# A change to a kernel

A Trainium2 kernel in raw Bass. Each change is traced through the code before it is run; then its result is given, and at the end why.

## The inputs

The reference program's inputs, by name, type and shape:

~~~text
x: float32 [1250, 1024]
src: int32 [21250]
dst: int32 [21250]
edge_weight: float32 [21250]
L0_gnn_bias: float32 [1024]
L0_ffn_enc_W: float32 [1024, 256]
L0_ffn_enc_b: float32 [256]
L0_ffn_s2c_W: float32 [256, 64]
L0_ffn_s2c_b: float32 [64]
L0_ffn_rW1: float32 [64, 64]
L0_ffn_rb1: float32 [64]
L0_ffn_rW2: float32 [64, 8]
L0_ffn_rb2: float32 [8]
L0_ffn_We1: float32 [8, 64, 128]
L0_ffn_be1: float32 [8, 128]
L0_ffn_We2: float32 [8, 128, 64]
L0_ffn_be2: float32 [8, 64]
L0_ffn_c2s_W: float32 [64, 256]
L0_ffn_c2s_b: float32 [256]
L0_ffn_dec_W: float32 [256, 1024]
L0_ffn_dec_b: float32 [1024]
L0_ffn_ln_g: float32 [1024]
L0_ffn_ln_b: float32 [1024]
L1_gnn_W: float32 [1024, 1024]
L1_gnn_b: float32 [1024]
L1_ffn_w_gate: float32 [384, 1024]
L1_ffn_w_up: float32 [384, 1024]
L1_ffn_w_down: float32 [1024, 384]
~~~

## The kernel

This version passes the check below. Parts that the changes do not touch are left out, as marked.

~~~python
from contextlib import ExitStack
import concourse.bass as bass
import numpy as np
from concourse import mybir
F32 = mybir.dt.float32
F32R = mybir.dt.float32r
BF16 = mybir.dt.bfloat16
F16 = mybir.dt.float16
I16 = mybir.dt.int16
U32 = mybir.dt.uint32
I32 = mybir.dt.int32
ALU = mybir.AluOpType
# ... lines 13 to 19 left out
TILES = N // P
PAIRS = TILES // 2
ET = E // P
EH = ET // 2
# ... lines 24 to 33 left out
QI = 384
QC = QI // 128
PAIR = 2 * P
# ... lines 37 to 62 left out
def build_matrices(nc, src, dst, weight, x, X, ident, WT, ct_dram, deg, dinv, deg_dram):
    with ExitStack() as ctx:
# ... lines 65 to 104 left out
        def chunk_pairs(eng, body):
            with eng.Fori(0, WCH // 2) as g:
# ... lines 107 to 146 left out
        def _(pool):
            pool.memset(ident[:, :], 0.0).then_inc(pool_link, 1)
            pool.wait_ge(pool_link, 1)
            pool.affine_select(out=ident[:, :], in_=ident[:, :], compare_op=ALU.not_equal, fill=1.0, base=0,
# ... lines 151 to 158 left out
            with pool.Fori(0, WCH // 2) as g:
# ... lines 160 to 170 left out
        def _(dve):
# ... lines 172 to 231 left out
            def one_hots_of(b):
# ... lines 233 to 236 left out
                with dve.Fori(lo + 2, hi - 2) as t:
# ... lines 238 to 246 left out
            with dve.Fori(0, WCH // 2) as g:
# ... lines 248 to 257 left out
        def _(pe):
# ... lines 259 to 261 left out
            for free in (block_copied, evacuated, w_split):
                pe.sem_inc(free, 2)
            for free in ct_out:
                pe.sem_inc(free, 16)
# ... lines 266 to 269 left out
            for k in range(3):
                for h in range(2):
                    at = (2 * k + h) * EH
                    ins = pe.transpose(TP[0][0:P, at:at + EH], rows[:, k, h], ident[0:EH, 0:EH])
# ... lines 274 to 280 left out
            def products(out, slot, start=False, stop=False):
                lhs = left[:, slot, :].rearrange("p a d -> p (a d)")
                for at in range(0, N, 512):
                    size = min(512, N - at)
                    ins = pe.matmul(out[:, at:at + size], lhs,
                                    right[:, slot, at:at + size].rearrange("p a d -> p (a d)"), start=start, stop=stop)
                return ins
            def build(g, k):
# ... lines 289 to 292 left out
                products(out, slice(0, 1), start=True)
                products(out, slice(1, 2)).then_inc(front_free, 1)
                width = min(WIN, N - WIN * b) if isinstance(b, int) else WIN
                pe.matmul(out[:, bass.ds(WIN * b, width)], eye[:, :], eye[:, 0:width], start=False, stop=False)
                with pe.Fori(lo + 2, hi - 2):
                    n = pe.snap(used, min_val=0, max_val=BLOCKS * ET)
                    pe.wait_ge(middle_ready, n + 1)
                    products(out, bass.ds(n % MIDDLE + ENDS, 1)).then_inc(middle_free, 1)
                    pe.reg_add(used, used, 1)
                pe.wait_ge(back_ready, b + 1)
                products(out, slice(2, 3))
                products(out, slice(3, 4), stop=True).then_inc(back_free, 1)
# ... lines 305 to 327 left out
        def _(act):
# ... lines 329 to 334 left out
                    act.wait_ge(moved[1][q], 64 * g + 64)
                elif k >= 4:
                    act.wait_ge(moved[0][q], 64 * g + (64 if not last_pair else 16))
                act.activation(block_out[:, q], B[k % 2][:, 0:N], ACT.Identity,
                               accum_out=degrees[:, bass.ds(b, 1)]).then_inc(block_copied, 1)
            def evacuate(g, par):
                act.wait_ge(ct_out[par], 16 * g + 16)
                for k in range(3):
                    j, m = 4 * k, min(4, TILES - 4 * k)
                    act.wait_ge(turned, 6 * g + 3 * par + k + 7)
                    act.activation(ct_stage[:, par, j:j + m, :],
                                   TP[(k + par) % 2][0:P, 0:128 * m].rearrange("p (j d) -> p j d", j=m),
                                   ACT.Identity).then_inc(evacuated, 1)
                wait_at(act, evacuated, 6 * g + 3 * par + 5)
                act.dma_start(ct_dram[:, bass.ds(2 * g + par, 1), :],
                              ct_stage[:, par, :, :].rearrange("p (a j) d -> p a (j d)", a=1)).then_inc(ct_out[par], 16)
            def round_weights(g, par):
                c = 2 * g + par
                wait_at(act, w_summed, c + 1)
                act.activation(WT[0][:, bass.ds(c, 1), :].rearrange("p a d -> p (a d)"), parts[:, par, 0], ACT.Identity
                               ).then_inc(w_high, 1)
            def body(g, with_w, last):
                for k in (2, 3, 4, 5):
                    copy(g, k, last)
                evacuate(g, 0)
                if with_w:
                    round_weights(g, 0)
                for k in (6, 7) + (() if last else (8, 9)):
                    copy(g, k, last)
                evacuate(g, 1)
                if with_w:
                    round_weights(g, 1)
            copy(0, 0)
            copy(0, 1)
            chunk_pairs(act, body)
            act.wait_ge(x_in, 16 * TILES)
            for sem in ct_out:
                act.wait_ge(sem, 16 * (CHUNKS // 2) + 16)
def wait_at(eng, sem, value):
    eng.wait_ge(sem, value)
    if not isinstance(value, int):
        eng.nop(nofuse=True)
class Steps:
    def __init__(self, eng, sem, base):
        self.eng, self.sem, self.base, self.n = eng, sem, base, 0
    def __call__(self, ins):
# ... lines 381 to 386 stand in the diff
    (bias0, enc_W, enc_b, s2c_W, s2c_b, rW1, rb1, rW2, rb2, We1, be1, We2, be2, c2s_W, c2s_b,
     dec_W, dec_b, ln_g, ln_b) = weights
    with ExitStack() as ctx:
        encW = sb(nc, ctx, "encW", [128, KD, H1])
        decW = sb(nc, ctx, "decW", [128, 2, D])
        s2cW = sb(nc, ctx, "s2cW", [128, 2, M1])
        rW1s = sb(nc, ctx, "rW1s", [M1, M1])
        rW2s = sb(nc, ctx, "rW2s", [M1, EX])
        We1s = sb(nc, ctx, "We1s", [M1, EX, 128])
        We2s = sb(nc, ctx, "We2s", [128, EX, M1])
        c2sW = sb(nc, ctx, "c2sW", [M1, H1])
        encb = sb(nc, ctx, "encb", [128, 2])
        s2cb = sb(nc, ctx, "s2cb", [M1, 1])
        rb1s = sb(nc, ctx, "rb1s", [M1, 1])
        be1s = sb(nc, ctx, "be1s", [128, EX])
        c2sb = sb(nc, ctx, "c2sb", [128, 2])
        rb2r = sb(nc, ctx, "rb2r", [P, EX])
        be2r = sb(nc, ctx, "be2r", [P, EX * M1])
        bias0r = sb(nc, ctx, "bias0r", [P, D])
        decbr = sb(nc, ctx, "decbr", [P, D])
        lngr = sb(nc, ctx, "lngr", [P, D])
        lnbr = sb(nc, ctx, "lnbr", [P, D])
        xn1 = sb(nc, ctx, "xn1", [P, 2, D])
        xn2 = sb(nc, ctx, "xn2", [P, 2, D])
        xT1 = [sb(nc, ctx, n, [128, KD, PAIR], F32R) for n in ("xT1_high", "xT1_low")]
        xT2 = sb(nc, ctx, "xT2", [128, KD, PAIR])
        flatT = sb(nc, ctx, "flatT", [128, 2, PAIR])
        contT = sb(nc, ctx, "contT", [M1, PAIR])
        routT = sb(nc, ctx, "routT", [M1, PAIR])
        hT = sb(nc, ctx, "hT", [128, EX, PAIR])
        logits = sb(nc, ctx, "logits", [P, 2, EX])
        top8 = sb(nc, ctx, "top8", [P, 2, EX])
        top_i = sb(nc, ctx, "top_i", [P, 2, EX], U32)
        top_f = sb(nc, ctx, "top_f", [P, 2, EX])
        lead = sb(nc, ctx, "lead", [P, 2, 2])
        share = sb(nc, ctx, "share", [P, 2, 2])
        iota8i = sb(nc, ctx, "iota8i", [P, EX], I32)
        iota8 = sb(nc, ctx, "iota8", [P, EX])
        first = sb(nc, ctx, "first_gate", [P, 2, EX])
        gates = sb(nc, ctx, "gates", [P, 2, EX])
        moe = sb(nc, ctx, "moe", [P, 2, M1])
        dec = sb(nc, ctx, "dec", [P, 2, D])
        mixed, moeT, spikT = dec[:, :, 0:EX * M1], contT, flatT
        stats = sb(nc, ctx, "stats", [P, 4, 2, 2, 6])
        mv = sb(nc, ctx, "mv", [P, 4, 2, 2])
        veps = sb(nc, ctx, "veps", [P, 4, 2])
        rstd = sb(nc, ctx, "rstd", [P, 4, 2])
        mhalf = sb(nc, ctx, "mhalf2", [P, 2])
        deg_most = sb(nc, ctx, "deg_most", [P, TILES])
        most = sb(nc, ctx, "most_parts", [1, 1])
        nmean = sb(nc, ctx, "nmean", [P, 2])
        spare = sb(nc, ctx, "spare", [1, 2])
        TR = [psum(nc, ctx, f"TR{i}", [128, 512]) for i in range(2)]
        Y = [psum(nc, ctx, f"Y{i}", [128, 512]) for i in range(2)]
        DP = [psum(nc, ctx, f"DP{i}", [128, 512]) for i in range(2)]
        F = [psum(nc, ctx, f"F{i}", [128, 512]) for i in range(2)]
        (w_in, consts, tr_ready, y_ready, y_free, f_ready, lead_ready, share_ready, moe_ready,
         dec_ready, dec_free, dec_done, x_biased, x_shifted, scaled, pool_steps,
         steps_first, steps_loop, steps_last, deg_found, parts_steps, rows_in) = sems(
            nc, ctx, "w_in", "consts", "tr_ready", "y_ready", "y_free", "f_ready", "lead_ready",
            "share_ready", "moe_ready", "dec_ready", "dec_free", "dec_done", "x_biased", "x_shifted", "scaled", "pool_steps", "steps_first", "steps_loop", "steps_last",
            "deg_found", "parts_steps", "rows_in")
        f_done = sems(nc, ctx, "f_done0", "f_done1")
        xn1_high = sems(nc, ctx, "xn1_high")[0]
        tr_free = sems(nc, ctx, "xn1_turned", "xn2_turned")
        xn_ready = sems(nc, ctx, "xn1_ready", "xn2_ready")
        var_ready = sems(nc, ctx, *(f"var_ready{k}" for k in range(1, 5)))
        rstd_ready = sems(nc, ctx, *(f"rstd_ready{k}" for k in range(1, 5)))
        LAST = PAIRS - 1
        LOADS = 17
        def pairs(eng, prologue, body):
            prologue()
            with eng.Fori(0, LAST - 1) as p:
# ... lines 460 to 467 stand in the diff
        @block.sync
        def _(sp):
            loads = []
            def load(tile, ap, slow=False, sem=w_in):
                loads.append(1)
                sp.dma_start(tile, ap, allow_slow_non_contiguous=slow).then_inc(sem, 16)
            def row(v, n):
                return v.rearrange("(a n) -> a n", a=1).broadcast_to([P, n])
            load(bias0r[:, :], row(bias0, D), sem=rows_in)
            load(lnbr[:, :], row(ln_b, D), sem=rows_in)
            load(encW[:, :, :], enc_W.rearrange("(k p) m -> p k m", p=128))
            load(encb[:, :], enc_b.rearrange("(c p) -> p c", p=128), True)
            load(s2cW[:, :, :], s2c_W.rearrange("(k p) m -> p k m", p=128))
            load(s2cb[:, :], s2c_b.rearrange("(p a) -> p a", a=1), True)
            load(rW1s[:, :], rW1)
            load(rb1s[:, :], rb1.rearrange("(p a) -> p a", a=1), True)
            load(rW2s[:, :], rW2)
            load(rb2r[:, :], row(rb2, EX))
            load(We1s[:, :, :], We1.rearrange("e m h -> m e h"))
            load(be1s[:, :], be1.rearrange("e h -> h e"), True)
            load(We2s[:, :, :], We2.rearrange("e h m -> h e m"))
            load(be2r[:, :], row(be2.rearrange("e m -> (e m)"), EX * M1))
            load(c2sW[:, :], c2s_W)
            load(c2sb[:, :], c2s_b.rearrange("(c p) -> p c", p=128), True)
            load(decW[:, :, :], dec_W.rearrange("(k p) d -> p k d", p=128))
            load(decbr[:, :], row(dec_b, D))
            load(lngr[:, :], row(ln_g, D))
            assert len(loads) == LOADS + 2
            sp.wait_ge(rows_in, 32)
            sp.wait_ge(w_in, 16 * LOADS)
        @block.tensor
        def _(pe):
            for free, n in ((y_free, 2), (dec_free, 2), (f_done[0], 1), (f_done[1], 1), (f_ready, 12)):
                pe.sem_inc(free, n)
            def turn(p, k, banks=range(4)):
                xn = (xn1, xn2)[k - 1]
                wait_at(pe, xn_ready[k - 1], p + 1)
                for j in banks:
                    if j >= 2:
                        wait_at(pe, tr_free[k - 1], 4 * p + j - 1)
                    elif k == 2:
                        wait_at(pe, tr_free[0], 4 * p + j + 3)
                    elif not is_first(p):
                        wait_at(pe, tr_free[1], 4 * p + j - 1)
                    for c in range(2):
                        for s in range(2):
                            at, f = PAIR * c + P * s, 128 * (2 * j + c)
                            ins = pe.transpose(TR[j % 2][:, at:at + P], xn[:, s, f:f + 128], ident[0:P, 0:P])
# ... lines 516 to 607 left out
        def _(act):
            def round_xn1(p):
                if not is_first(p):
                    wait_at(act, y_ready, 4 * p)
                for j in range(4):
                    wait_at(act, tr_ready, fill(p, 1) + j + 1)
# ... lines 614 to 624 left out
            def body(p, n, m):
# ... lines 626 to 651 left out
                for part in range(4):
                    wait_at(act, dec_free, 4 * p + part + 3)
                    at = dec[:, part // 2, 512 * (part % 2):512 * (part % 2) + 512]
                    act.activation(at, at, ACT.Sigmoid).then_inc(dec_done, 1)
            pairs(act, prologue, body)
        @block.gpsimd
        def _(pool):
# ... lines 659 to 666 left out
            def first_norm(p, k):
# ... lines 668 to 670 left out
                if is_first(p):
# ... lines 672 to 696 left out
        def _(dve):
# ... lines 698 to 713 left out
            def normalise(step, p, k, meanwhile=None):
# ... lines 715 to 718 left out
                if not is_first(p):
                    wait_at(dve, tr_ready, fill(p, k) - 4)
# ... lines 721 to 742 left out
            def evacuate_xn2(p):
                wait_at(dve, f_ready, 12 * p + 1)
                for j in range(4):
                    wait_at(dve, tr_ready, fill(p, 2) + j + 1)
# ... lines 747 to 843 left out
            dve.wait_ge(scaled, PAIRS)
def quant_view(CT):
    return CT[:, :, :, :].rearrange("p c t d -> p (c t d)").bitcast(F32)[:, 0:2 * QC * D].rearrange("p (m d) -> p m d", d=D)
class Dequantise:
# ... lines 848 to 852 left out
    def scales(self, dve, step, w, n):
        if not isinstance(n, int) or n > 0:
# ... lines 855 to 872 left out
def chunk_products(pe, out, high, low, counts, before=None):
    for i in range(TILES):
        if before is not None:
            before(i)
        for part in (high, low):
            for at in range(0, N, 512):
                size = min(512, N - at)
                ins = pe.matmul(out[:, at:at + size], part[:, i, :], counts[:, i, :, :].rearrange("p c d -> p (c d)")[:, at:at + size],
                                start=(i == 0 and part is high), stop=(i == TILES - 1 and part is low))
    return ins
def aggregate_rest(nc, X, CT, ct_dram, AG, CTf, high, low, A, value, scale4, shift4, passes):
    with ExitStack() as ctx:
# ... lines 885 to 896 left out
        def _(dve):
            with if_needed(dve):
# ... lines 899 to 903 left out
                with dve.Fori(0, KD) as f:
# ... lines 905 to 917 left out
        def _(pe):
            with if_needed(pe):
                with pe.Fori(0, KD) as f:
                    wait_at(pe, rest_staged, f + 1)
                    chunk_products(pe, A[0], high[:, 0], low[:, 0], CTf).then_inc(rest_done, 1)
def aggregate(nc, X, CT, ct_dram, w1raw, AG, scale4, shift4, passes, w_layer1, w_gate, w_up):
    with ExitStack() as ctx:
# ... lines 925 to 936 left out
        GU = quant_view(CT)
        block = ctx.enter_context(nc.Block())
        @block.sync
        def _(sp):
# ... lines 941 to 945 left out
            sp.dma_start(GU[:, 0:QC], w_gate.rearrange("(m p) d -> p m d", p=128)).then_inc(quant_in, 16)
            sp.dma_start(GU[:, QC:2 * QC], w_up.rearrange("(m p) d -> p m d", p=128)).then_inc(quant_in, 16)
# ... lines 948 to 958 left out
        def _(act):
# ... lines 960 to 968 left out
            with act.Fori(0, KD // 2) as g:
# ... lines 970 to 972 left out
        def _(dve):
# ... lines 974 to 982 left out
            def add(f, par):
                wait_at(dve, agg_ready, f + 3)
                at = AG[:, bass.ds(f, 1), :].rearrange("p a n -> p (a n)")
                dve.tensor_tensor(at, A[par][:, 0:N], at, ALU.add).then_inc(agg_done, 1)
# ... lines 987 to 993 left out
            with dve.Fori(0, KD // 2 - 1) as g:
# ... lines 995 to 1001 left out
        def _(pe):
            def products(f, par, before=None):
                wait_at(pe, staged_ready, f + 1 + 2)
                wait_at(pe, agg_done, f + 1)
                chunk_products(pe, A[par], high[:, par], low[:, par], CTf, before).then_inc(agg_ready, 1)
            def tile_ready(i):
                pe.wait_ge(counts_ready, i + 1)
            for free in (agg_ready, agg_done, staged_ready):
                pe.sem_inc(free, 2)
            products(0, 0, tile_ready)
            products(1, 1)
            with pe.Fori(1, KD // 2) as g:
                for par in range(2):
                    products(2 * g + par, par)
def layer1_gnn(nc, X, GU, w1raw, AG, dinv, scale5, shift5, largest, w_layer1, bias1):
    with ExitStack() as ctx:
# ... lines 1018 to 1036 left out
        LAST = PAIRS - 1
# ... lines 1038 to 1041 left out
        def weights_of(m):
            return GU[:, bass.ds(m, 1), :].rearrange("p m (b k) -> p (m b) k", k=32)
# ... lines 1044 to 1054 left out
        def _(pool):
# ... lines 1056 to 1058 left out
            quant.divide(pool, weights_of(2 * QC - 1), 0)
            quant.multiply(pool, weights_of(2 * QC - 1), 0)
            with pool.Fori(0, PAIRS) as g:
# ... lines 1062 to 1076 left out
        def _(pe):
            pe.sem_inc(z_free, 4)
            pe.sem_inc(pool_steps, 4)
            def products(part, k):
                s, half = part // 2, part % 2
                for n, (a, b) in enumerate(PARTS):
                    ins = pe.matmul(Z[part][0:P, :], (agh, agl)[a][:, s, k, :],
                                    (W1h, W1l)[b][:, k, 512 * half:512 * half + 512],
                                    start=(k == 0 and n == 0), stop=(k == KD - 1 and n == 2))
                return ins
            pe.wait_ge(ag_split, 2)
            for k in range(KD):
                pe.wait_ge(w1_split, k + 1)
                for part in range(4):
                    ins = products(part, k)
                    if k == KD - 1:
                        ins.then_inc(z_ready, 1)
            with pe.Fori(1, PAIRS) as g:
                for part in range(4):
                    wait_at(pe, ag_split, 2 * g + part // 2 + 1)
                    wait_at(pe, z_free, 4 * g + part + 1)
                    for k in range(KD):
                        ins = products(part, k)
                    ins.then_inc(z_ready, 1)
        @block.scalar
        def _(act):
# ... lines 1103 to 1110 left out
            with act.Fori(0, LAST) as g:
# ... lines 1112 to 1115 left out
        def _(dve):
# ... lines 1117 to 1119 left out
            def dense(g, s):
                for half in range(2):
                    part = 2 * s + half
                    wait_at(dve, z_ready, 4 * g + part + 1)
                    at = slice(512 * half, 512 * half + 512)
                    dve.scalar_tensor_tensor(z[:, s, at], Z[part][0:P, :], dinv[:, bass.ds(2 * g + s, 1)],
                                             biasr[:, at], ALU.mult, ALU.add).then_inc(z_free, 1)
# ... lines 1127 to 1149 left out
                assert step.n == X3_STEPS, step.n
            low(0, 0)
            low(1, 1)
            for k in range(KD):
                dve.wait_ge(w1_high, k + 1)
                dve.tensor_tensor(W1l[:, k], w1raw[:, k % RAW], W1h[:, k].bitcast(F32), ALU.subtract
                                  ).then_inc(w1_split, 1)
            step = Steps(dve, first_steps, 0)
            quant.scales(dve, step, weights_of(2 * QC - 1), 0)
            quant.round(dve, step, weights_of(2 * QC - 1), 0)
            dve.wait_ge(bias_in, 16)
            dve.wait_ge(zeroed, 2)
            with dve.Fori(0, LAST) as g:
                body(Steps(dve, loop_steps, X3_STEPS * g), g, True)
            body(Steps(dve, last_steps, 0), LAST, False)
            dve.wait_ge(quant.ready, PAIRS + 1)
def quantised_ffn(nc, X, GU, AG, ident, scale5, shift5, largest, w_down, out):
    with ExitStack() as ctx:
        guT = [sb(nc, ctx, n, [128, KD, 2 * QI], F32R) for n in ("guT_high", "guT_low")]
        wd = GU[:, 0:QC, :].rearrange("p m d -> p (m d)").rearrange("p (c k) -> p c k", k=QI)
        wdT = [w[:, 0:QC * D // (2 * QI), :].rearrange("p k n -> p (k n)").rearrange("p (k n) -> p k n", n=D)
               for w in guT]
        q = sb(nc, ctx, "q", [P, 2, D])
        qT = [sb(nc, ctx, n, [128, 2, KD, PAIR], F32R) for n in ("qT_high", "qT_low")]
        o_magic = sb(nc, ctx, "o_magic", [128, 2, QC, P])
        oq = sb(nc, ctx, "oq", [128, 2, QC, P])
        oq_parts = [sb(nc, ctx, n, [128, 2, QC, P], F32R) for n in ("oq_high", "oq_low")]
        magic = sb(nc, ctx, "magic", [128, 2])
        big = sb(nc, ctx, "big", [128, 16])
        red = sb(nc, ctx, "red", [128, 16])
        sc = sb(nc, ctx, "sc", [128, 16])
        coef = sb(nc, ctx, "coef5", [P, 2, TILES])
        big2 = sb(nc, ctx, "big2", [128, 2, PAIRS])
        big3 = sb(nc, ctx, "big3", [128, 2, QC])
        TQ = [psum(nc, ctx, f"TQ{i}", [128, 512]) for i in range(2)]
        H = [psum(nc, ctx, f"H{i}", [128, 512]) for i in range(3)]
        O = [psum(nc, ctx, f"O{i}", [128, 512]) for i in range(2)]
        (wd_in, steps, reduced, magic_set, q_ready, w_ready, w_high, w_done, tq_ready, tq_high, tq_done, oq_steps, u_ready, h_ready, h_done, g_scaled, g_ready, u_scaled,
         sigmoid_done, s_scaled, gated, g2_magic, g2_scaled, o_scaled, oq_ready, o_ready, o_done, stored, q_steps,
         coef_ready, measured, found) = sems(
            nc, ctx, "wd_in", "steps6", "reduced", "magic_set", "q_ready", "w_ready6", "w_high", "w_done", "tq_ready",
            "tq_high", "tq_done", "oq_steps", "u_ready", "h_ready6",
            "h_done", "g_scaled", "g_ready", "u_scaled", "sigmoid_done", "s_scaled", "gated", "g2_magic", "g2_scaled",
            "o_scaled", "oq_ready", "o_ready", "o_done", "stored", "q_steps", "coef_ready", "measured", "found")
        quant = Dequantise(nc, ctx, "wd_quant", KD * QI // 32)
        wd_blocks = wd.rearrange("p c k -> p (c k)").rearrange("p (b k) -> p b k", k=32)
# ... lines 1196 to 1202 stand in the diff
                m, j = fill // 2, fill % 2
                return [w[:, 4 * j:4 * j + 4, 128 * m:128 * m + 128] for w in guT], 4
            c = fill - W_FILLS
            return [w[:, :, 128 * c:128 * c + 128] for w in wdT], QC
        def turned(fill, chunks):
            return WB[fill % len(WB)][:, 0:128 * chunks].rearrange("p (k n) -> p k n", k=chunks)
        def pair_fill(par, j):
            return [t[:, bass.ds(par, 1), 2 * j:2 * j + 2, :].rearrange("p b a n -> p (b a n)") for t in qT]
        def scales(dve, step, a, n):
            step(dve.tensor_scalar(sc[:, a:a + n], red[:, a:a + n], 1.0 / 32767.0, 1e-12, ALU.mult, ALU.max))
            step(dve.reciprocal(sc[:, a + 8:a + 8 + n], sc[:, a:a + n]))
        @block.gpsimd
        def _(pool):
            pool.memset(magic[:, 0:1], MAGIC).then_inc(magic_set, 1)
            pool.memset(magic[:, 1:2], -MAGIC).then_inc(magic_set, 1)
            def reduce(n, a, k):
                pool.wait_ge(found, n + 1)
                pool.partition_all_reduce(red[:, a:a + k], big[:, a:a + k], 128, RMAX).then_inc(reduced, 1)
            reduce(0, 0, 1)
            quant.divide(pool, wd_blocks, 0)
            quant.multiply(pool, wd_blocks, 0)
            reduce(1, 1, 2)
            pool.wait_ge(coef_ready, 2)
            for c in range(QC):
                pool.tensor_scalar(U[:, c], U[:, c], sc[:, 10:11], MAGIC, ALU.mult, ALU.add).then_inc(u_scaled, 1)
            for c in range(QC):
                pool.wait_ge(u_scaled, c + 1)
                pool.tensor_scalar(U[:, c], U[:, c], -MAGIC, 32767.0, ALU.add, ALU.min).then_inc(u_ready, 1)
            reduce(2, 3, 1)
            reduce(3, 4, 1)
        @block.vector
        def _(dve):
            step = Steps(dve, steps, 0)
            def low_weights(fills):
                for fill in fills:
# ... lines 1238 to 1250 stand in the diff
                for s in range(2):
# ... lines 1252 to 1262 stand in the diff
                wait_at(dve, h_done, 3 * g + 6)
                dve.tensor_reduce(big2[:, :, bass.ds(g, 1)],
# ... lines 1265 to 1282 stand in the diff
                integers(g + 2)
                measure(g - 1)
            low_pair(PAIRS - 1, (PAIRS - 1) % 2)
            dve.wait_ge(wd_in, 16)
            quant.scales(dve, step, wd_blocks, 0)
            measure(PAIRS - 3)
            quant.round(dve, step, wd_blocks, 0)
            measure(PAIRS - 2)
            measure(PAIRS - 1)
            dve.wait_ge(measured, PAIRS)
            dve.tensor_reduce(big[:, 1:3], big2[:, :, :], AX.X, ALU.max).then_inc(found, 1)
            dve.wait_ge(reduced, 2)
            scales(dve, step, 1, 2)
            dve.sem_inc(coef_ready, 1)
            def gate_integers(c):
                dve.wait_ge(g_scaled, c + 1)
                dve.tensor_scalar(G[:, c], G[:, c], -MAGIC, 32767.0, ALU.add, ALU.min).then_inc(g_ready, 1)
            gate_integers(0)
            gate_integers(1)
            low_weights(range(W_FILLS, W_FILLS + D_FILLS // 2))
            for c in range(QC):
                dve.wait_ge(s_scaled, c + 1)
                s = S[:, c % 2]
                step(dve.tensor_scalar(s, s, -MAGIC, 65535.0, ALU.add, ALU.min))
                dve.scalar_tensor_tensor(G[:, c], s, 1.0 / 65536.0, G[:, c], ALU.mult, ALU.mult).then_inc(gated, 1)
                if c + 2 < QC:
                    gate_integers(c + 2)
                dve.wait_ge(gated, c + 1)
                step(dve.tensor_reduce(big3[:, 0, c:c + 1], G[:, c], AX.X, ALU.max, apply_absolute_value=True))
            step(dve.tensor_reduce(big[:, 6:7], big3[:, 0], AX.X, ALU.max))
            dve.tensor_tensor(big[:, 3:4], big[:, 6:7], sc[:, 1:2], ALU.mult).then_inc(found, 1)
            low_weights(range(W_FILLS + D_FILLS // 2, W_FILLS + D_FILLS))
            dve.wait_ge(reduced, 3)
            scales(dve, step, 3, 1)
            dve.tensor_tensor(sc[:, 7:8], sc[:, 1:2], sc[:, 11:12], ALU.mult).then_inc(coef_ready, 1)
            step(dve.tensor_tensor(sc[:, 5:6], sc[:, 3:4], sc[:, 2:3], ALU.mult))
            for c in range(QC):
                dve.wait_ge(g2_scaled, c + 1)
                dve.wait_ge(u_ready, c + 1)
                step(dve.scalar_tensor_tensor(G[:, c], G[:, c], 32767.0, U[:, c], ALU.min, ALU.mult))
                step(dve.tensor_reduce(big3[:, 1, c:c + 1], G[:, c], AX.X, ALU.max, apply_absolute_value=True))
            step(dve.tensor_reduce(big[:, 5:6], big3[:, 1], AX.X, ALU.max))
            dve.tensor_tensor(big[:, 4:5], big[:, 5:6], sc[:, 5:6], ALU.mult).then_inc(found, 1)
            dve.wait_ge(reduced, 4)
            scales(dve, step, 4, 1)
            dve.tensor_tensor(sc[:, 6:7], sc[:, 5:6], sc[:, 12:13], ALU.mult).then_inc(coef_ready, 1)
            def quantised(i, s):
                wait_at(dve, o_scaled, i + 1)
                wait_at(dve, o_ready, 2 * i + 2)
                part = Steps(dve, oq_steps, 2 * i)
                part(dve.tensor_scalar(oq[:, s], o_magic[:, s], -MAGIC, 32767.0, ALU.add, ALU.min))
                part(dve.tensor_copy(oq_parts[0][:, s], oq[:, s]))
                dve.tensor_tensor(oq_parts[1][:, s], oq[:, s], oq_parts[0][:, s].bitcast(F32), ALU.subtract
                                  ).then_inc(oq_ready, 1)
            def add_down(i):
                for half in range(2):
                    wait_at(dve, o_ready, 2 * i + half + 1 + 4)
                    t = tile_of(X, i)[:, 512 * half:512 * half + 512]
                    dve.scalar_tensor_tensor(t, O[half][0:P, :], sc[0:P, 4:5], t, ALU.mult, ALU.add
                                             ).then_inc(o_done, 1)
            quantised(0, 0)
            quantised(1, 1)
            with dve.Fori(0, PAIRS - 1) as g:
                for s in range(2):
                    add_down(2 * g + s)
                    quantised(2 * g + 2 + s, s)
            add_down(TILES - 2)
            add_down(TILES - 1)
        @block.scalar
        def _(act):
            def high_weights(fill):
                (high, low), chunks = weight_fill(fill)
                act.wait_ge(w_ready, fill + 1)
                act.activation(high, turned(fill, chunks), ACT.Identity).then_inc(w_high, 1)
            def evacuate(g, par, banks):
                if not isinstance(g, int):
                    wait_at(act, h_ready, 3 * g)
                for j in banks:
                    wait_at(act, tq_ready, Q_FILLS * g + j + 1)
                    act.activation(pair_fill(par, j)[0], TQ[j % 2][:, 0:2 * PAIR], ACT.Identity).then_inc(tq_high, 1)
            def products_out(g, j):
                wait_at(act, h_ready, 3 * g + j + 1 + 3)
                act.activation(AG[:, 2 * j:2 * j + 2, bass.ds(PAIR * g, PAIR)],
                               H[j][:, 0:2 * PAIR].rearrange("p (a n) -> p a n", a=2), ACT.Identity,
# ... lines 1367 to 1377 stand in the diff
                evacuate(g + 1, (g + 1) % 2, (2, 3))
                products_out(g, 2)
            for j in range(QC):
                products_out(PAIRS - 1, j)
            for fill in range(W_FILLS, W_FILLS + D_FILLS // 2):
                high_weights(fill)
            act.wait_ge(magic_set, 2)
            act.wait_ge(coef_ready, 2)
            def gate_steps(c):
                in_steps(G[:, c], G[:, c], sc[:, 9:10]).then_inc(g_scaled, 1)
            gate_steps(0)
            gate_steps(1)
            for c in range(QC):
                act.wait_ge(g_ready, c + 1)
                if c >= 2:
                    act.wait_ge(gated, c - 1)
                act.activation(S[:, c % 2], G[:, c], ACT.Sigmoid, scale=sc[:, 1:2]).then_inc(sigmoid_done, 1)
                if c + 2 < QC:
                    gate_steps(c + 2)
                act.wait_ge(sigmoid_done, c + 1)
                in_steps(S[:, c % 2], S[:, c % 2], 65536.0).then_inc(s_scaled, 1)
            for fill in range(W_FILLS + D_FILLS // 2, W_FILLS + D_FILLS):
                high_weights(fill)
            act.wait_ge(coef_ready, 3)
            for c in range(QC):
                in_steps(G[:, c], G[:, c], sc[:, 7:8]).then_inc(g2_magic, 1)
                act.wait_ge(g2_magic, c + 1)
                act.activation(G[:, c], G[:, c], ACT.Identity, bias=magic[:, 1:2]).then_inc(g2_scaled, 1)
            act.wait_ge(coef_ready, 4)
            def down_steps(i, s):
                if not isinstance(i, int):
                    wait_at(act, oq_ready, i - 1)
                in_steps(o_magic[:, s], G[:, :, bass.ds(P * i, P)], sc[:, 6:7]).then_inc(o_scaled, 1)
            down_steps(0, 0)
            down_steps(1, 1)
            with act.Fori(1, PAIRS) as g:
                for s in range(2):
                    down_steps(2 * g + s, s)
        @block.tensor
        def _(pe):
            for free, n in ((w_done, len(WB)), (tq_done, 2), (h_done, 3), (h_ready, 3), (o_done, 2), (o_ready, 4)):
                pe.sem_inc(free, n)
            def turn_weights(w, at, fill, chunks):
                pe.wait_ge(w_done, fill + 1)
                for k in range(chunks):
                    ins = pe.transpose(WB[fill % len(WB)][:, 128 * k:128 * k + 128], w[:, at + 128 * k:at + 128 * k + 128],
                                       ident[:, :])
                ins.then_inc(w_ready, 1)
            def turn(g, banks):
                wait_at(pe, q_ready, g + 1)
                for j in banks:
                    wait_at(pe, tq_done, Q_FILLS * g + j + 1)
                    for c in range(2):
                        for s in range(2):
                            at, f = PAIR * c + P * s, 128 * (2 * j + c)
                            ins = pe.transpose(TQ[j % 2][:, at:at + P], q[:, s, f:f + 128], ident[0:P, 0:P])
                    ins.then_inc(tq_ready, 1)
# ... lines 1435 to 1442 stand in the diff
                            for n, (a, b) in enumerate(PARTS):
                                w = guT[a][:, k, 128 * (2 * j + m):128 * (2 * j + m) + 128]
                                ins = pe.matmul(H[j][:, PAIR * m:PAIR * m + PAIR], w,
# ... lines 1446 to 1457 stand in the diff
            pe.wait_ge(tq_done, Q_FILLS * PAIRS + 2)
            for c in range(D_FILLS):
                turn_weights(wd[:, c], 0, W_FILLS + c, QC)
            pe.wait_ge(w_done, W_FILLS + D_FILLS + len(WB))
            with pe.Fori(0, PAIRS) as g:
                for s in range(2):
                    wait_at(pe, oq_ready, 2 * g + s + 1)
                    for half in range(2):
                        wait_at(pe, o_done, 4 * g + 2 * s + half + 1)
                        for k in range(QC):
                            for n, (a, b) in enumerate(PARTS):
                                ins = pe.matmul(O[half][0:P, :], oq_parts[a][:, s, k, :],
                                                wdT[b][:, k, 512 * half:512 * half + 512],
                                                start=(k == 0 and n == 0), stop=(k == QC - 1 and n == 2))
                        ins.then_inc(o_ready, 1)
        @block.sync
        def _(sp):
            sp.wait_ge(w_ready, W_FILLS)
            sp.dma_start(wd, w_down.rearrange("(c p) k -> p c k", p=128)).then_inc(wd_in, 16)
            with sp.Fori(0, PAIRS) as g:
                for s in range(2):
                    sp.wait_ge(o_done, 4 * g + 2 * s + 2 + 2)
                    sp.nop(nofuse=True)
                    sp.dma_start(out.rearrange("(t p) d -> p t d", p=P)[:, bass.ds(2 * g + s, 1), :],
                                 X[:, bass.ds(2 * g + s, 1), :]).then_inc(stored, 16)
            sp.wait_ge(stored, 16 * TILES)
def program(nc, a, out):
    with ExitStack() as top:
        ident = sb(nc, top, "ident", [128, 128])
        X = sb(nc, top, "X", [P, TILES, D])
        dinv, scale4, shift4, scale5, shift5 = (
            sb(nc, top, n, [P, TILES]) for n in ("dinv", "scale4", "shift4", "scale5", "shift5"))
        largest = sb(nc, top, "largest", [128, TILES])
        deg = sb(nc, top, "deg", [P, TILES])
        passes = sb(nc, top, "passes", [1, 1], I32)
        ct_dram = nc.dram_tensor("ct_dram", (P, CHUNKS, TILES * 128), I16).ap()
        with ExitStack() as ctx:
            WT = [sb(nc, ctx, n, [128, WCH, D], F32R) for n in ("WT_high", "WT_low")]
            deg_dram = nc.dram_tensor("deg_dram", (BLOCKS * WIN,), F32).ap()
            build_matrices(nc, a["src"], a["dst"], a["edge_weight"], a["x"], X, ident, WT, ct_dram, deg, dinv,
                           deg_dram)
            layer0(nc, [a["L0_" + n] for n in LAYER0], X, ident, WT, scale4, shift4, deg, dinv, passes)
        CT = sb(nc, top, "CT", [128, CHUNKS, TILES, 128], I16)
        AG = sb(nc, top, "AG", [128, KD, N])
        with ExitStack() as ctx:
            w1raw = sb(nc, ctx, "w1raw", [128, RAW, D])
            aggregate(nc, X, CT, ct_dram, w1raw, AG, scale4, shift4, passes, a["L1_gnn_W"], a["L1_ffn_w_gate"],
                      a["L1_ffn_w_up"])
            layer1_gnn(nc, X, quant_view(CT), w1raw, AG, dinv, scale5, shift5, largest, a["L1_gnn_W"], a["L1_gnn_b"])
        quantised_ffn(nc, X, quant_view(CT), AG, ident, scale5, shift5, largest, a["L1_ffn_w_down"], out)
def kernel(**inputs):
    import concourse.bacc as bacc
    from concourse.bass_utils import run_bass_kernel_spmd
# ... lines 1511 to 1518 left out
~~~

## The check

Each version is built for the chip and then run in the instruction-level simulator with its race detector on. The run must end, and the outputs must be finite and agree with the reference within bounds. A version can fail by a data race, a semaphore race, a deadlock, NaN or inf, wrong values, a read of memory that it has not written, or a refusal by the build. The simulator fills memory that was never written with NaN and refuses most reads of bytes that still belong to an earlier tile.

## Change 1, to the kernel above

~~~diff
--- before.py
+++ after.py
@@ -381,6 +381,8 @@
         ins.then_inc(self.sem, 1)
         self.n += 1
         wait_at(self.eng, self.sem, self.base + self.n)
+def is_first(i):
+    return isinstance(i, int) and i == 0
 def tile_of(X, i):
     return X[:, bass.ds(i, 1), :].rearrange("p a d -> p (a d)")
 def layer0(nc, weights, X, ident, WT, scale4, shift4, deg, dinv, passes):
@@ -460,8 +462,6 @@
                 body(p, p + 1, p + 2)
             body(LAST - 1, LAST, None)
             body(LAST, None, None)
-        def is_first(p):
-            return isinstance(p, int) and p == 0
         def fill(p, k):
             return 8 * p + 4 * (k - 1)
         block = ctx.enter_context(nc.Block())
@@ -1196,7 +1196,9 @@
         G, U = AG[:, 0:QC], AG[:, QC:2 * QC]
         S = AG[:, 2 * QC:2 * QC + 2]
         W_FILLS, D_FILLS, Q_FILLS = 4 * QC, KD, 4
-        WB = TQ + O
+        WB = O
+        def fills_for(j):
+            return range(4 * j, 4 * j + 4)
         block = ctx.enter_context(nc.Block())
         def weight_fill(fill):
             if fill < W_FILLS:
@@ -1238,13 +1240,13 @@
                     (high, low), chunks = weight_fill(fill)
                     dve.wait_ge(w_high, fill + 1)
                     dve.tensor_tensor(low, turned(fill, chunks), high.bitcast(F32), ALU.subtract).then_inc(w_done, 1)
-            def low_pair(g, par):
-                for j in range(Q_FILLS):
+            def low_pair(g, par, banks=range(Q_FILLS)):
+                for j in banks:
                     high, low = pair_fill(par, j)
                     wait_at(dve, tq_high, Q_FILLS * g + j + 1)
                     dve.tensor_tensor(low, TQ[j % 2][:, 0:2 * PAIR], high.bitcast(F32), ALU.subtract
                                       ).then_inc(tq_done, 1)
-            def integers(g, between=()):
+            def integers(g):
                 if not isinstance(g, int) or g > 0:
                     wait_at(dve, tq_ready, Q_FILLS * g)
                 lstep = Steps(dve, q_steps, 2 * g)
@@ -1252,11 +1254,9 @@
                     ins = dve.tensor_scalar(q[:, s], tile_of(X, 2 * g + s), coef[:, 0, bass.ds(2 * g + s, 1)],
                                             coef[:, 1, bass.ds(2 * g + s, 1)], ALU.mult, ALU.add)
                 lstep(ins)
-                low_weights(between[0:2])
                 for s in range(2):
                     ins = dve.tensor_scalar(q[:, s], q[:, s], MAGIC, None, ALU.add)
                 lstep(ins)
-                low_weights(between[2:4])
                 dve.tensor_scalar(q[:, :, :].rearrange("p s d -> p (s d)"), q[:, :, :].rearrange("p s d -> p (s d)"),
                                   -MAGIC, 32767.0, ALU.add, ALU.min).then_inc(q_ready, 1)
             def measure(g):
@@ -1265,18 +1265,20 @@
                                   AG[:, 0:2 * QC, bass.ds(PAIR * g, PAIR)].rearrange("p (a m) n -> p a m n", a=2),
                                   AX.XY, ALU.max, apply_absolute_value=True).then_inc(measured, 1)
             dve.tensor_reduce(big[:, 0:1], largest[:, :], AX.X, ALU.max).then_inc(found, 1)
-            low_weights(range(0, 3))
+            low_weights(fills_for(0))
             dve.wait_ge(reduced, 1)
             scales(dve, step, 0, 1)
             for k, c in ((0, scale5), (1, shift5)):
                 ins = dve.tensor_scalar(coef[:, k], c[:, :], sc[0:P, 8:9], None, ALU.mult)
             ins.then_inc(coef_ready, 1)
             dve.wait_ge(coef_ready, 1)
-            integers(0, range(3, 7))
-            low_weights(range(7, W_FILLS))
+            integers(0)
             low_pair(0, 0)
             integers(1)
-            low_pair(1, 1)
+            low_weights(fills_for(1))
+            low_pair(1, 1, (0, 1))
+            low_weights(fills_for(2))
+            low_pair(1, 1, (2, 3))
             integers(2)
             with dve.Fori(1, PAIRS - 2) as g:
                 low_pair(g + 1, (g + 1) % 2)
@@ -1367,11 +1369,17 @@
                                scale=sc[:, 0:1]).then_inc(h_done, 1)
             def in_steps(out, value, factor):
                 return act.activation(out, value, ACT.Identity, scale=factor, bias=magic[:, 0:1])
-            for fill in range(W_FILLS):
+            for fill in fills_for(0):
                 high_weights(fill)
             act.wait_ge(coef_ready, 1)
             evacuate(0, 0, range(Q_FILLS))
-            with act.Fori(0, PAIRS - 1) as g:
+            for j in range(QC):
+                products_out(0, j)
+                if j + 1 < QC:
+                    for fill in fills_for(j + 1):
+                        high_weights(fill)
+                    evacuate(1, 1, (2 * j, 2 * j + 1))
+            with act.Fori(1, PAIRS - 1) as g:
                 products_out(g, 0)
                 evacuate(g + 1, (g + 1) % 2, (0, 1))
                 products_out(g, 1)
@@ -1435,8 +1443,13 @@
             def products(g, par, more):
                 wait_at(pe, tq_done, Q_FILLS * g + Q_FILLS + 2)
                 for j in range(QC):
+                    if is_first(g) and j > 0:
+                        for fill in fills_for(j):
+                            turn_weights(GU[:, fill // 2], 512 * (fill % 2), fill, 4)
                     if more and j > 0:
                         turn(g + 1, (2 * j - 2, 2 * j - 1))
+                    if is_first(g):
+                        pe.wait_ge(w_done, 4 * j + 4 + len(WB))
                     wait_at(pe, h_done, 3 * g + j + 1)
                     for m in range(2):
                         for k in range(KD):
@@ -1446,12 +1459,11 @@
                                                 qT[b][:, bass.ds(par, 1), k, :].rearrange("p a n -> p (a n)"),
                                                 start=(k == 0 and n == 0), stop=(k == KD - 1 and n == 2))
                     ins.then_inc(h_ready, 1)
-            for m in range(2 * QC):
-                for j in range(2):
-                    turn_weights(GU[:, m], 512 * j, 2 * m + j, 4)
-            pe.wait_ge(w_done, W_FILLS + len(WB))
+            for fill in fills_for(0):
+                turn_weights(GU[:, fill // 2], 512 * (fill % 2), fill, 4)
             turn(0, range(Q_FILLS))
-            with pe.Fori(0, PAIRS - 1) as g:
+            products(0, 0, True)
+            with pe.Fori(1, PAIRS - 1) as g:
                 products(g, g % 2, True)
             products(PAIRS - 1, (PAIRS - 1) % 2, False)
             pe.wait_ge(quant.ready, 1)
~~~

### Trace

**Step 1. The diff in order.**
- `is_first` moves from `layer0` to module level.
- `WB = TQ + O` becomes `WB = O`: 2 PSUM banks instead of 4. `fills_for(j)` is fills 4j to 4j+3.
- `low_pair` gains `banks`. `integers` loses `between` and its two `low_weights` calls.
- DVE prologue: fills 0-3, `integers(0)`, `low_pair(0, 0)`, `integers(1)`, fills 4-7, half of pair 1, fills 8-11, the other half, `integers(2)`.
- ACT: fills 0-3, then pair 0 is peeled with fills 4-7 and 8-11 inside it. The loop starts at 1.
- PE `products`: for pair 0, j > 0, it turns weights first and then waits `w_done >= 4j + 4 + len(WB)`. The prologue turns fills 0-3 only, and the loop starts at 1.

**Step 2. Names.** `is_first(g)` gets a Python 0 only in `products(0, 0, True)`. A loop value fails `isinstance`, and PAIRS - 1 is not 0. `layer0` resolves the global name with the same body. Nothing else changes there.

**Step 3. Do the fills for j cover what products j reads?** QC = QI // 128 = 3, so W_FILLS = 12. The matmul reads `guT[a][:, k, 128 * (2 * j + m):...]`, that is column blocks 2j and 2j+1 for all k. `weight_fill` sends fill to block fill // 2, rows 4*(fill % 2) onward. Fills 4j to 4j+3 are exactly those blocks with k from 0 to 7, so KD = 8. The PE wait for j=0 is 6 = 2 + 4 low parts, for j=1 it is 10, for j=2 it is 14. Each low part follows its high part through `w_high`, so both are covered.

**Step 4. Bank reuse with two banks.** The PE starts `w_done` at 2. `turn_weights` waits `w_done >= fill + 1`. Fill 2 overwrites O[0] and needs 3, which is the low part of fill 0. That follows ACT's read of the same bank, so neither reader meets the write.

**Step 5. Can the prologue stall?** PE turns fills 0-3, with DVE's low parts 0-3 in step with it; `w_done` reaches 6. `turn(0)` bank 0 needs `q_ready` 1 from `integers(0)`; bank 2 needs `tq_done` 3, the first of `low_pair(0, 0)`. `integers(1)` needs `tq_ready` 4, which is met. PE products j=0 need `tq_done` 6 and `w_done` 6, and give `h_ready` 4. ACT's `products_out(0, 0)` waits for 4, then takes fills 4-7. PE fill 6 needs `w_done` 7, the low part of 4, which DVE does directly after `integers(1)`. `turn(1, (0, 1))` needs `q_ready` 2 and `tq_done` 5 and 6, all met. PE waits for `w_done` 10, met by lows 4-7, and then `h_ready` becomes 5. DVE runs `low_pair(1, 1, (0, 1))` after ACT's evacuation, and `tq_done` becomes 8. PE turns fills 8-11, then banks 2 and 3 at `tq_done` 7 and 8, then waits for 14. ACT and DVE have the same order. The prologue advances.

**Step 6. Loop joins.** At g=1 PE waits `tq_done` 10 = 2 + 8, all of pairs 0 and 1. ACT's `evacuate(2, 0)` waits `h_ready` 6, the end of pair 0, before it overwrites qT[0]. Evacuating pair 1 as an int takes no such wait, but qT[1] has no earlier reader. DVE's `integers(2)` waits `tq_ready` 8. Trip counts agree: PE and ACT cover pair 0, then 1 to PAIRS - 2, then the last.

**Step 7. Is guT written while it is read?** ACT writes fill 4 only after `h_ready` 4, the end of the j=0 matmuls. Fill 8 comes after `h_ready` 5. These are ordered, and the columns are also disjoint.

**Step 8. GU and the load of wd.** `sp.wait_ge(w_ready, W_FILLS)` still waits for all 12 turns before it overwrites `GU[:, 0:QC]`. The moved turns lie under that count.

**Step 9. What else uses WB? The down weights.** D_FILLS = KD = 8, fills 12 to 19, through the same `turn_weights`, `high_weights` and `low_weights`. These lines did not change, but the number of banks did. After the pairs, `w_done` = 2 + 12 = 14.
- PE: fill 12 needs 13 and fill 13 needs 14, and both proceed. Fill 14 needs `w_done` 15, which is the low part of fill 12.
- ACT, after the last `products_out`: `for fill in range(W_FILLS, W_FILLS + D_FILLS // 2): high_weights(fill)` is fills 12, 13, 14, 15. High 14 waits `w_ready` 15, so it needs PE's fill 14. Only after all four comes `gate_steps(0)`, which increments `g_scaled`.
- DVE: does it take low 12 before it needs ACT? After `sem_inc(coef_ready, 1)` it runs `gate_integers(0)`, which opens with `dve.wait_ge(g_scaled, c + 1)`, then `gate_integers(1)`, and only then `low_weights(range(W_FILLS, W_FILLS + D_FILLS // 2))`.

So PE waits for `w_done` 15 from DVE, DVE waits for `g_scaled` 1 from ACT, and ACT waits for `w_ready` 15 from PE. No other printed engine increments any of the three: Pool gives `u_scaled`, `u_ready` and `reduced`, and SP only starts DMAs.

**Step 10. Check against the old count.** With four banks `w_done` stood at 4 + 12 = 16, and fill 15 needed 16. All four turns passed with no low part of the down weights, exactly D_FILLS // 2. With two banks only fills 12 and 13 pass. The omitted or unseen lines cannot help, since ACT and DVE from the loops to these waits are printed in order.

**Step 11. Later places.** The second half, fills 16-19, would meet the same shape, with ACT's highs before `coef_ready` 3, but DVE takes those lows before its wait on `reduced` 3. The final `w_done` wait of 22 equals 2 + 20.

**Step 12. Weighing.** The pair-0 interleaving holds in counts, banks and order, and no race or wrong index was found before the stall. The cycle of step 9 is independent of timing, because each engine's queue keeps its waits in order. The forecast is a deadlock in the down-weight phase of `quantised_ffn`.

Verdict before the run: it deadlocks (chance of passing: 3 in 100).

### Result

The version deadlocked.

~~~text
DeadlockException: Deadlock detected!
simulate(): machine quiescent with 54 timeline(s) still parked — deadlock:
  core 0 I-7754: parked on SemWait { wait: SyncWait { sync_type: semaphore, id: 245, ant_name: Some("found"), wait_mode: sem_ge_imm, wait_value: Some(3), wait_reg: None }, receive_overhead_ns: 35 }
  core 0 I-8001: parked on SemWait { wait: SyncWait { sync_type: semaphore, id: 229, ant_name: Some("g_scaled"), wait_mode: sem_ge_imm, wait_value: Some(1), wait_reg: None }, receive_overhead_ns: 7 }
  core 0 I-8360: parked on SemWait { wait: SyncWait { sync_type: semaphore, id: 219, ant_name: Some("w_ready6"), wait_mode: sem_ge_imm, wait_value: Some(15), wait_reg: None }, receive_overhead_ns: 8 }
[cut]
~~~

## Trying a fix

Step 9 found this cycle. Line I-8001, `g_scaled` 1, is DVE in `gate_integers(0)`; I-8360, `w_ready6` 15, is ACT at fill 14; I-7754, `found` 3, is Pool waiting downstream. PE's line is cut. DVE must take lows 12 to 15 before its gate waits.

~~~diff
--- before.py
+++ after.py
@@ -1300,7 +1300,7 @@
                 dve.wait_ge(g_scaled, c + 1)
                 dve.tensor_scalar(G[:, c], G[:, c], -MAGIC, 32767.0, ALU.add, ALU.min).then_inc(g_ready, 1)
+            low_weights(range(W_FILLS, W_FILLS + D_FILLS // 2))
             gate_integers(0)
             gate_integers(1)
-            low_weights(range(W_FILLS, W_FILLS + D_FILLS // 2))
             for c in range(QC):
                 dve.wait_ge(s_scaled, c + 1)
~~~

ACT issues highs 12 to 15 before its gate steps, so DVE's lows now match that order. Low 12 raises `w_done` to 15 and frees fill 14; low 13 frees fill 15. For fills 16 to 19, ACT and DVE leave the gate loop without needing PE, and the total stays 22. No count or buffer changes. The remaining risk is a fault after the old stall, or one in a left-out line. Chance of passing: 93 in 100.

The patched version passed the check.

The run confirms that the move ends the deadlock and that no later check fails; the patched version was not run on a chip. It cures the fault and keeps both PSUM banks and the pair-0 interleaving. "DVE must take lows 12 to 15" asks too much: fill 15 waits for `w_done` 16, so lows 12 and 13 suffice. Lows 14 and 15 now also precede the gate integers, which breaking the cycle does not require.

## Why change 1 failed

The rule: the releases that return a bank's credit must come, in their engine's queue, before any wait whose increment needs that credit. It follows from `pe.wait_ge(w_done, fill + 1)` and from the order in which each engine issues its waits.

Before the change the same waits passed only because `WB = TQ + O` supplied a credit for each fill that ACT takes ahead of `gate_steps(0)`.

The code decides the case. A chip would hang too (not run): the Trainium skill, on debugging hangs, names unsatisfiable semaphore waits as a cause.

The trace in hindsight. The forecast was right. Step 9 decided it by following the shrunken `WB` into the down-weight fills, whose lines the change left alone, and step 10 held on why four banks were enough. Step 9 leaves `magic_set` out of Pool's semaphores, which does not touch the cycle. The failing run parks past the pairs, which supports the stall-free prologue of steps 5 and 6. The patched version keeps the pair-0 interleaving and the two banks, so its pass bears out steps 3 to 8 in the simulator, and step 11 on fills 16 to 19.

To carry over. When a change takes banks from a ring shared by several phases, count the credits for every phase that uses it. Test there whether the producer can run as far ahead as one consumer demands before the engine that returns the credits reaches its releases.
